# Reordering of the ScalarE work in the epilogue between the last batch and the Sinkhorn phase

A Trainium2 kernel in raw Bass, reviewed for correctness before it was run.

## The reference

~~~python
import numpy as np
import jax
import jax.numpy as jnp
def _softmax(x, axis=-1):
    return jax.nn.softmax(x, axis=axis)
def _gelu(x):
    return jax.nn.gelu(x, approximate=True)
def _silu(x):
    return jax.nn.silu(x)
def _sigmoid(x):
    return jax.nn.sigmoid(x)
def _layernorm(x, axis=-1, eps=1e-05):
    m = jnp.mean(x, axis=axis, keepdims=True)
    v = jnp.var(x, axis=axis, keepdims=True)
    return (x - m) / jnp.sqrt(v + eps)
def _scatter_add(tgt, idx, src, axis=0):
    return tgt.at[idx].add(src)
def _segment_sum(src, seg, n):
    return jax.ops.segment_sum(src, seg, n)
kernel_name = 'mk_xattn_ffn_d2_seqx_r8_ec6e37'
def setup_inputs(seed: int=0):
    np.random.seed(seed)
    _w = jnp.asarray
    def _rec_inputs():
        import jax
        import jax.numpy as jnp
        _rk = jax.random.key(seed)
        x = 0.0002417 + 0.9998 * jax.random.normal(jax.random.fold_in(_rk, 1), (4, 512, 128), jnp.float32)
        _lenS = 512 - jax.random.randint(jax.random.fold_in(_rk, 7), (4,), 0, max(1, 512 // 4) + 1, jnp.int32)
        _lenS2 = 154 - jax.random.randint(jax.random.fold_in(_rk, 8), (4,), 0, max(1, 154 // 4) + 1, jnp.int32)
        _ctx_1024P = jax.random.normal(jax.random.fold_in(_rk, 11), (4, 16, 128), jnp.float32)
        _ctx_1024c = jax.random.dirichlet(jax.random.fold_in(_rk, 511), 0.3 * jnp.ones((16,), jnp.float32), (4, 154))
        _ctx_1024t = jnp.einsum('bsk,bkd->bsd', _ctx_1024c, _ctx_1024P)
        _ctx_1024t = _ctx_1024t * jax.lax.rsqrt(jnp.mean(jnp.square(_ctx_1024t)) + 1e-12) * 0.953939
        ctx_1024 = 7.22013e-05 + 1.00017 * (_ctx_1024t + 0.3 * jax.random.normal(jax.random.fold_in(_rk, 611), (4, 154, 128), jnp.float32))
        _validS = jnp.arange(512)[None, :] < _lenS[:, None]
        _validS2 = jnp.arange(154)[None, :] < _lenS2[:, None]
        _causal = jnp.tril(jnp.ones((512, 512), dtype=bool))
        mask_BxS2_if0 = jnp.where(jnp.ones((4, 154), dtype=bool), 0, 1).astype(jnp.int32)
        return (x, ctx_1024, mask_BxS2_if0)
    x, ctx_1024, mask_BxS2_if0 = _rec_inputs()
    def _L0_xattn_setup():
        import jax, jax.numpy as jnp
        import numpy as np
        import math
        B, M, D, H, NK = (4, 256, 128, 16, 5)
        HD = D // H
        def _gather_pad0(x, idx):
            Bx, Hx, W, hd = x.shape
            valid = (idx >= 0) & (idx < W)
            idxc = jnp.clip(idx, 0, W - 1).reshape(Bx, Hx, -1)
            g = jnp.take_along_axis(x, idxc[..., None], axis=2)
            g = g.reshape(idx.shape + (hd,))
            return g * valid[..., None].astype(x.dtype)
        key = jax.random.key(seed)
        ks = jax.random.split(key, 9)
        w = lambda k, shape: jax.random.normal(k, shape, jnp.float32) * 0.02
        return {'k': jax.random.normal(ks[0], (B, M, D), jnp.float32), 'v': jax.random.normal(ks[1], (B, M, D), jnp.float32), 'q': jax.random.normal(ks[2], (B, M, D), jnp.float32), 'mask': jnp.zeros((B, M), jnp.int32), 'Wk': w(ks[3], (D, D)), 'bk': jnp.zeros((D,), jnp.float32), 'Wv': w(ks[4], (D, D)), 'bv': jnp.zeros((D,), jnp.float32), 'Wq': w(ks[5], (D, D)), 'bq': jnp.zeros((D,), jnp.float32), 'Woff': w(ks[6], (H * NK, D)), 'boff': jnp.zeros((H * NK,), jnp.float32), 'Wo': w(ks[7], (D, D)), 'bo': jnp.zeros((D,), jnp.float32)}
    _L0_xattn_all = _L0_xattn_setup()
    _L0_xattn_in = {k: v for k, v in _L0_xattn_all.items() if k in ('Wk', 'bk', 'Wv', 'bv', 'Wq', 'bq', 'Woff', 'boff', 'Wo', 'bo')}
    del _L0_xattn_all
    def _L0_ffn_setup():
        import jax, jax.numpy as jnp
        import numpy as np
        E = 32
        K = 4
        H = 128
        I = 96
        ROUTED_SCALING_FACTOR = 1.0
        key = jax.random.key(seed)
        k0, k1, k2, k3, k4, k5 = jax.random.split(key, 6)
        return {'hidden_states': jax.random.normal(k0, (1, 256, H), jnp.float32), 'gate_w': jax.random.normal(k1, (E, H), jnp.float32) * 0.02, 'w1': jax.random.normal(k2, (E, H, I), jnp.float32) * 0.02, 'w3': jax.random.normal(k3, (E, H, I), jnp.float32) * 0.02, 'w2': jax.random.normal(k4, (E, I, H), jnp.float32) * 0.02, 'e_bias': jax.random.normal(k5, (E,), jnp.float32) * 0.02}
    _L0_ffn_all = _L0_ffn_setup()
    _L0_ffn_in = {k: v for k, v in _L0_ffn_all.items() if k in ('gate_w', 'w1', 'w3', 'w2', 'e_bias')}
    del _L0_ffn_all
    def _L1_xattn_setup():
        import jax, jax.numpy as jnp
        import numpy as np
        DIM = 128
        NUM_HEADS = 16
        HEAD_DIM = DIM // NUM_HEADS
        LN_EPS = 1e-05
        key = jax.random.key(seed)
        ks = jax.random.split(key, 12)
        B, S = (2, 256)
        queries = jax.random.normal(ks[0], (B, S, DIM), dtype=jnp.float32)
        keys = jax.random.normal(ks[1], (B, S, DIM), dtype=jnp.float32)
        values = jax.random.normal(ks[2], (B, S, DIM), dtype=jnp.float32)
        scale = 1.0 / np.sqrt(DIM)
        Wq = jax.random.uniform(ks[3], (NUM_HEADS, DIM, HEAD_DIM), jnp.float32, -scale, scale)
        bq = jax.random.uniform(ks[4], (NUM_HEADS, HEAD_DIM), jnp.float32, -scale, scale)
        Wk = jax.random.uniform(ks[5], (NUM_HEADS, DIM, HEAD_DIM), jnp.float32, -scale, scale)
        bk = jax.random.uniform(ks[6], (NUM_HEADS, HEAD_DIM), jnp.float32, -scale, scale)
        Wv = jax.random.uniform(ks[7], (NUM_HEADS, DIM, HEAD_DIM), jnp.float32, -scale, scale)
        bv = jax.random.uniform(ks[8], (NUM_HEADS, HEAD_DIM), jnp.float32, -scale, scale)
        gamma = jnp.ones((DIM,), dtype=jnp.float32)
        beta = jnp.zeros((DIM,), dtype=jnp.float32)
        return {'queries': queries, 'keys': keys, 'values': values, 'Wq': Wq, 'bq': bq, 'Wk': Wk, 'bk': bk, 'Wv': Wv, 'bv': bv, 'gamma': gamma, 'beta': beta}
    _L1_xattn_all = _L1_xattn_setup()
    _L1_xattn_in = {k: v for k, v in _L1_xattn_all.items() if k in ('Wq', 'bq', 'Wk', 'bk', 'Wv', 'bv', 'gamma', 'beta')}
    del _L1_xattn_all
    def _L1_ffn_setup():
        import jax, jax.numpy as jnp
        import numpy as np
        EPS = 0.05
        N_ITERS = 20
        TOP_K = 2
        def _sinkhorn(cost, n_iters=N_ITERS, epsilon=EPS):
            la = cost / epsilon
            for _ in range(n_iters):
                la = la - jax.scipy.special.logsumexp(la, axis=-1, keepdims=True)
                la = la - jax.scipy.special.logsumexp(la, axis=-2, keepdims=True)
            return jnp.exp(la)
        key = jax.random.key(seed)
        k0, k1, k2, k3, k4 = jax.random.split(key, 5)
        B, T, D, F, E = (2, 256, 128, 512, 8)
        x = jax.random.normal(k0, (B, T, D), dtype=jnp.float32)
        gate_W = jax.random.normal(k1, (E, D), dtype=jnp.float32) * 0.02
        W_gate = jax.random.normal(k2, (E, F, D), dtype=jnp.float32) * 0.02
        W_up = jax.random.normal(k3, (E, F, D), dtype=jnp.float32) * 0.02
        W_down = jax.random.normal(k4, (E, D, F), dtype=jnp.float32) * 0.02
        return {'x': x, 'gate_W': gate_W, 'W_gate': W_gate, 'W_up': W_up, 'W_down': W_down}
    _L1_ffn_all = _L1_ffn_setup()
    _L1_ffn_in = {k: v for k, v in _L1_ffn_all.items() if k in ('gate_W', 'W_gate', 'W_up', 'W_down')}
    del _L1_ffn_all
    return {'x': x, 'ctx_1024': ctx_1024, 'mask_BxS2_if0': mask_BxS2_if0, 'L0_xattn_Wk': _L0_xattn_in['Wk'], 'L0_xattn_bk': _L0_xattn_in['bk'], 'L0_xattn_Wv': _L0_xattn_in['Wv'], 'L0_xattn_bv': _L0_xattn_in['bv'], 'L0_xattn_Wq': _L0_xattn_in['Wq'], 'L0_xattn_bq': _L0_xattn_in['bq'], 'L0_xattn_Woff': _L0_xattn_in['Woff'], 'L0_xattn_boff': _L0_xattn_in['boff'], 'L0_xattn_Wo': _L0_xattn_in['Wo'], 'L0_xattn_bo': _L0_xattn_in['bo'], 'L0_ffn_gate_w': _L0_ffn_in['gate_w'], 'L0_ffn_w1': _L0_ffn_in['w1'], 'L0_ffn_w3': _L0_ffn_in['w3'], 'L0_ffn_w2': _L0_ffn_in['w2'], 'L0_ffn_e_bias': _L0_ffn_in['e_bias'], 'L1_xattn_Wq': _L1_xattn_in['Wq'], 'L1_xattn_bq': _L1_xattn_in['bq'], 'L1_xattn_Wk': _L1_xattn_in['Wk'], 'L1_xattn_bk': _L1_xattn_in['bk'], 'L1_xattn_Wv': _L1_xattn_in['Wv'], 'L1_xattn_bv': _L1_xattn_in['bv'], 'L1_xattn_gamma': _L1_xattn_in['gamma'], 'L1_xattn_beta': _L1_xattn_in['beta'], 'L1_ffn_gate_W': _L1_ffn_in['gate_W'], 'L1_ffn_W_gate': _L1_ffn_in['W_gate'], 'L1_ffn_W_up': _L1_ffn_in['W_up'], 'L1_ffn_W_down': _L1_ffn_in['W_down']}
def reference(x, ctx_1024, mask_BxS2_if0, L0_xattn_Wk, L0_xattn_bk, L0_xattn_Wv, L0_xattn_bv, L0_xattn_Wq, L0_xattn_bq, L0_xattn_Woff, L0_xattn_boff, L0_xattn_Wo, L0_xattn_bo, L0_ffn_gate_w, L0_ffn_w1, L0_ffn_w3, L0_ffn_w2, L0_ffn_e_bias, L1_xattn_Wq, L1_xattn_bq, L1_xattn_Wk, L1_xattn_bk, L1_xattn_Wv, L1_xattn_bv, L1_xattn_gamma, L1_xattn_beta, L1_ffn_gate_W, L1_ffn_W_gate, L1_ffn_W_up, L1_ffn_W_down):
    import jax
    import jax.numpy as jnp
    def _L0_xattn_ref(k, v, q, mask, Wk, bk, Wv, bv, Wq, bq, Woff, boff, Wo, bo):
        import jax, jax.numpy as jnp
        import numpy as np
        import math
        B, M, D, H, NK = (4, 256, 128, 16, 5)
        HD = D // H
        def _gather_pad0(x, idx):
            Bx, Hx, W, hd = x.shape
            valid = (idx >= 0) & (idx < W)
            idxc = jnp.clip(idx, 0, W - 1).reshape(Bx, Hx, -1)
            g = jnp.take_along_axis(x, idxc[..., None], axis=2)
            g = g.reshape(idx.shape + (hd,))
            return g * valid[..., None].astype(x.dtype)
        Bq, Q, _ = q.shape
        key_len = k.shape[1]
        K = jnp.einsum('bmd,ed->bme', k, Wk) + bk
        V = jnp.einsum('bmd,ed->bme', v, Wv) + bv
        Qp = jnp.einsum('bqd,ed->bqe', q, Wq) + bq
        off = jnp.einsum('bqd,ed->bqe', Qp, Woff) + boff
        off = off.reshape(Bq, Q, H, NK).transpose(0, 2, 1, 3)
        Kh = K.reshape(Bq, key_len, H, HD).transpose(0, 2, 1, 3)
        Vh = V.reshape(Bq, key_len, H, HD).transpose(0, 2, 1, 3)
        Qh = Qp.reshape(Bq, Q, H, HD).transpose(0, 2, 1, 3)
        loc = jnp.arange(Q, dtype=jnp.float32)[:, None]
        left = -NK // 2
        ref = jnp.arange(left, NK + left, dtype=jnp.float32)
        sign_lens = (1 - mask).sum(-1).astype(jnp.float32) - 1.0
        loc_x = jnp.mod(ref + off + loc, sign_lens[:, None, None, None])
        xg = loc_x / (key_len - 1) * 2.0 - 1.0
        ix = ((xg + 1.0) * key_len - 1.0) / 2.0
        x0 = jnp.floor(ix)
        dx = ix - x0
        i0 = x0.astype(jnp.int32)
        i1 = i0 + 1
        w0 = (1.0 - dx)[..., None]
        w1 = dx[..., None]
        sk = 0.5 * (w0 * _gather_pad0(Kh, i0) + w1 * _gather_pad0(Kh, i1))
        sv = 0.5 * (w0 * _gather_pad0(Vh, i0) + w1 * _gather_pad0(Vh, i1))
        scores = jnp.einsum('bhqd,bhqkd->bhqk', Qh / math.sqrt(HD), sk)
        attn = jax.nn.softmax(scores, axis=-1)
        ctx = jnp.einsum('bhqk,bhqkd->bhqd', attn, sv)
        ctx = ctx.transpose(0, 2, 1, 3).reshape(Bq, Q, H * HD)
        return jnp.einsum('bqd,ed->bqe', ctx, Wo) + bo
    def _L0_ffn_ref(hidden_states, gate_w, w1, w3, w2, e_bias):
        import jax, jax.numpy as jnp
        import numpy as np
        E = 32
        K = 4
        H = 128
        I = 96
        ROUTED_SCALING_FACTOR = 1.0
        orig_shape = hidden_states.shape
        x = hidden_states.reshape(-1, orig_shape[-1])
        T = x.shape[0]
        router_logits = x @ gate_w.T
        scores = jax.nn.sigmoid(router_logits.astype(jnp.float32))
        _, topk_ids = jax.lax.top_k(scores + e_bias[None, :], K)
        topk_w = jnp.take_along_axis(scores, topk_ids, axis=1)
        topk_w = topk_w / jnp.sum(topk_w, axis=1, keepdims=True)
        combine = jnp.zeros((T, E), jnp.float32).at[jnp.arange(T)[:, None], topk_ids].add(topk_w)
        g = jnp.einsum('th,ehi->tei', x, w1)
        u = jnp.einsum('th,ehi->tei', x, w3)
        a = jax.nn.silu(g) * u * combine[:, :, None].astype(x.dtype)
        out = jnp.einsum('tei,eih->th', a, w2)
        out = out * ROUTED_SCALING_FACTOR
        return out.reshape(orig_shape)
    def _L1_xattn_ref(queries, keys, values, Wq, bq, Wk, bk, Wv, bv, gamma, beta):
        import jax, jax.numpy as jnp
        import numpy as np
        DIM = 128
        NUM_HEADS = 16
        HEAD_DIM = DIM // NUM_HEADS
        LN_EPS = 1e-05
        q = jnp.einsum('bsd,hdk->bhsk', queries, Wq) + bq[None, :, None, :]
        k = jnp.einsum('bsd,hdk->bhsk', keys, Wk) + bk[None, :, None, :]
        v = jnp.einsum('bsd,hdk->bhsk', values, Wv) + bv[None, :, None, :]
        scores = jnp.einsum('bhsk,bhtk->bhst', q, k) / jnp.sqrt(jnp.float32(HEAD_DIM))
        probs = jax.nn.softmax(scores, axis=-1)
        attended = jnp.einsum('bhst,bhtk->bhsk', probs, v)
        B, H, S, K = attended.shape
        attended = attended.transpose(0, 2, 1, 3).reshape(B, S, H * K)
        mean = jnp.mean(attended, axis=-1, keepdims=True)
        var = jnp.mean(jnp.square(attended - mean), axis=-1, keepdims=True)
        normed = (attended - mean) * jax.lax.rsqrt(var + LN_EPS)
        return normed * gamma + beta
    def _L1_ffn_ref(x, gate_W, W_gate, W_up, W_down):
        import jax, jax.numpy as jnp
        import numpy as np
        EPS = 0.05
        N_ITERS = 20
        TOP_K = 2
        def _sinkhorn(cost, n_iters=N_ITERS, epsilon=EPS):
            la = cost / epsilon
            for _ in range(n_iters):
                la = la - jax.scipy.special.logsumexp(la, axis=-1, keepdims=True)
                la = la - jax.scipy.special.logsumexp(la, axis=-2, keepdims=True)
            return jnp.exp(la)
        B, T, D = x.shape
        xf = x.reshape(B * T, D)
        logits = xf @ gate_W.T
        pi = _sinkhorn(-logits)
        _, top_idx = jax.lax.top_k(pi, TOP_K)
        g = jnp.einsum('nd,efd->enf', xf, W_gate)
        u = jnp.einsum('nd,efd->enf', xf, W_up)
        y = jnp.einsum('enf,edf->end', jax.nn.silu(g) * u, W_down)
        n_ar = jnp.arange(xf.shape[0])
        out = jnp.zeros_like(xf)
        for k in range(TOP_K):
            out = out + y[top_idx[:, k], n_ar] * pi[:, k:k + 1]
        return out.reshape(B, T, D)
    x = x + _L0_xattn_ref(ctx_1024, ctx_1024, _layernorm(x, axis=-1), mask_BxS2_if0, L0_xattn_Wk, L0_xattn_bk, L0_xattn_Wv, L0_xattn_bv, L0_xattn_Wq, L0_xattn_bq, L0_xattn_Woff, L0_xattn_boff, L0_xattn_Wo, L0_xattn_bo)
    x = x + _L0_ffn_ref(_layernorm(x, axis=-1), L0_ffn_gate_w, L0_ffn_w1, L0_ffn_w3, L0_ffn_w2, L0_ffn_e_bias)
    x = x + _L1_xattn_ref(_layernorm(x, axis=-1), ctx_1024, ctx_1024, L1_xattn_Wq, L1_xattn_bq, L1_xattn_Wk, L1_xattn_bk, L1_xattn_Wv, L1_xattn_bv, L1_xattn_gamma, L1_xattn_beta)
    x = x + _L1_ffn_ref(_layernorm(x, axis=-1), L1_ffn_gate_W, L1_ffn_W_gate, L1_ffn_W_up, L1_ffn_W_down)
    return x
_drawn_inputs = setup_inputs
def setup_inputs(seed=0):
    import zlib
    import numpy as np
    out = dict(_drawn_inputs(seed))
    spreads = {'L0_xattn_bk': (0.0, 0.8),
     'L0_xattn_bv': (0.0, 0.8),
     'L0_xattn_bq': (0.0, 0.8),
     'L0_xattn_boff': (0.0, 0.8),
     'L0_xattn_bo': (0.0, 0.1),
     'L1_xattn_gamma': (1.0, 0.2),
     'L1_xattn_beta': (0.0, 0.1)}
    factors = {'L0_xattn_Wk': 8.0,
     'L0_xattn_Wv': 4.98,
     'L0_xattn_Wq': 8.0,
     'L0_xattn_Woff': 8.0,
     'L0_xattn_Wo': 3.868,
     'L0_ffn_gate_w': 8.0,
     'L0_ffn_w1': 8.0,
     'L0_ffn_w3': 8.0,
     'L0_ffn_w2': 8.0,
     'L0_ffn_e_bias': 8.0,
     'L1_xattn_bq': 6.292,
     'L1_xattn_bk': 64.0,
     'L1_ffn_gate_W': 64.0,
     'L1_ffn_W_gate': 64.0,
     'L1_ffn_W_up': 64.0,
     'L1_ffn_W_down': 64.0}
    for name, (base, spread) in spreads.items():
        noise = np.random.default_rng([zlib.crc32(name.encode()), seed]).standard_normal(out[name].shape)
        drawn = base * np.exp(spread * noise) if base else spread * noise
        out[name] = jnp.asarray(drawn.astype(out[name].dtype))
    for name, factor in factors.items():
        out[name] = (out[name] * factor).astype(out[name].dtype)
    return out
~~~

## The kernel before

This version deadlocked:

~~~text
DeadlockException: Deadlock detected!
simulate(): machine quiescent with 53 timeline(s) still parked — deadlock:
  core 0 I-10034: parked on DeviceAcquire { device: Engine { engine: PE, component: WAIT_STAGE }, role: OTHER, parts: DeviceParts { mask: 65535, mode: 0 } }
  core 0 I-10034: parked on SemWait { wait: SyncWait { sync_type: semaphore, id: 119, ant_name: Some("xn_ready"), wait_mode: sem_ge_imm, wait_value: Some(2), wait_reg: None }, receive_overhead_ns: 29 }
  core 0 I-10035: parked on DeviceAcquire { device: Engine { engine: PE, component: WAIT_STAGE }, role: OTHER, parts: DeviceParts { mask: 65535, mode: 0 } }
  core 0 I-10036: parked on DeviceAcquire { device: Engine { engine: PE, component: WAIT_STAGE }, role: OTHER, parts: DeviceParts { mask: 65535, mode: 0 } }
  core 0 I-10037: parked on DeviceAcquire { device: Engine { engine: PE, component: WAIT_STAGE }, role: OTHER, parts: DeviceParts { mask: 65535, mode: 0 } }
  core 0 I-10039: parked on DeviceAcquire { device: Engine { engine: PE, component: WAIT_STAGE }, role: OTHER, parts: DeviceParts { mask: 65535, mode: 0 } }
  core 0 I-10040: parked on DeviceAcquire { device: Engine { engine: PE, component: WAIT_STAGE }, role: OTHER, parts: DeviceParts { mask: 65535, mode: 0 } }
  core 0 I-10041: parked on DeviceAcquire { device: Engine { engine: PE, component: WAIT_STAGE }, role: OTHER, parts: DeviceParts { mask: 65535, mode: 0 } }
[cut]
~~~

Parts that the change does not touch are left out, as marked.

~~~python
import math
from contextlib import ExitStack
import concourse.bass as bass
from concourse import mybir
F32 = mybir.dt.float32
F32R = mybir.dt.float32r
BF16 = mybir.dt.bfloat16
I32 = mybir.dt.int32
U32 = mybir.dt.uint32
ALU = mybir.AluOpType
ACT = mybir.ActivationFunctionType
AX_X = mybir.AxisListType.X
P = 128
B, S, D = 4, 512, 128
M = 154
H, HD = 16, 8
NK = 5
QT = S // P
GH = 4
NG = H // GH
HK = H * NK
CW = 162
# ... lines 23 to 26 left out
SINK = 20
EPS = 1e-5
EXP_FLOOR = -87.33654
NT = B * QT
# ... lines 31 to 42 left out
def seq_kernel(nc, a, out):
    ctx = ExitStack()
    with ctx:
        def sb(name, shape, dt=F32, where=ctx):
            return where.enter_context(nc.sbuf_tensor(name, shape, dt))
        def sem(name):
            return ctx.enter_context(nc.semaphore(name))
        PS = ctx.enter_context(nc.psum_tensor("PS", [P, 8, 512], F32))
# ... lines 51 to 79 left out
        XR = sb("XR", [P, NT, D])
# ... lines 81 to 83 left out
        CST = sb("CST", [P, NT, E1])
        XI = sb("XI", [P, QT, D])
        XX = sb("XX", [P, 2 * QT, D])
# ... lines 87 to 249 left out
        INV_SQRT = 1.0 / math.sqrt(HD)
# ... lines 251 to 353 left out
                        if n == 5:
                            c.link(pool.tensor_tensor(part[:, 0:1], part[:, 0:1], part[:, 4:5], ALU.add))
                    pool.tensor_copy(ctok[:, :, g * GH * HD:(g + 1) * GH * HD],
                                     part[:, 0].rearrange("p (t c) -> p t c", t=QT)).then_inc(s["ctok_pool"], 1)
                    pool.wait_ge(s["ctok_pool"], g + 1)
            def split_queries():
                c = Steps(pool, s["split_step"])
                for g in range(NG):
                    pool.wait_ge(s["q1_ev"], g + 1)
                    c.link(pool.tensor_scalar(qhi[:, g % 2, :], qhi[:, g % 2, :].bitcast(F32), pcol[:, 3:4], None, ALU.mult))
                    pool.tensor_tensor(qf[:, g, :], qtmp[:, g, :], qhi[:, g % 2, :].bitcast(F32), ALU.add)\
                        .then_inc(s["qf_ready"], 1)
            def keep(slot):
                pool.tensor_tensor(XR[:, bass.ds(slot * QT, QT), :], XX[:, QT:],
                                   beta[:].unsqueeze(1).to_broadcast([P, QT, D]), ALU.add).then_inc(s["kept"], 1)
            def add_attention(slot, n):
                pool.wait_ge(s["att_normed"], n)
                pool.tensor_tensor(att[:], att[:], gamma[:].unsqueeze(1).to_broadcast([P, QT, D]), ALU.mult)\
                    .then_inc(s["gamma_step"], 1)
                pool.wait_ge(s["gamma_step"], n)
                rows = bass.ds(slot * QT, QT)
                pool.tensor_tensor(XR[:, rows, :], XR[:, rows, :], att[:], ALU.add).then_inc(s["x3_ready"], 1)
            def split_weights(loaded, split, weights):
                pool.wait_ge(loaded, 48)
                for n, (high, low, raw) in enumerate(weights):
                    pool.tensor_copy(high[:], raw[:]).then_inc(split, 1)
                    pool.wait_ge(split, 2 * n + 1)
                    pool.tensor_tensor(low[:], raw[:], high[:].bitcast(F32), ALU.subtract).then_inc(split, 1)
            prepare()
            finish_turn(pool, "pool")
            pool.wait_ge(late_consts_in, 16 * N_LATE)
            pool.tensor_copy(ident3b[:], ident3[:]).then_inc(consts_made, 1)
            combine()
            prepare()
            finish_turn(pool, "pool")
            def turn_of_loop(b, more):
                tail_of_previous()
                keep(b)
                add_attention(b - 1, 1)
                combine()
                split_queries()
                if more:
                    prepare()
                finish_turn(pool, "pool")
            with pool.Fori(1, B - 1) as b:
                turn_of_loop(b, True)
            turn_of_loop(B - 1, False)
            tail_of_previous()
            keep(0)
            add_attention(B - 1, 1)
            split_queries()
            pool.wait_ge(s["kept"], 1)
            add_attention(0, 2)
            finish_turn(pool, "pool")
            pool.tensor_copy(xhall[:], XT3[:]).then_inc(x_split, 1)
            pool.wait_ge(x_split, 1)
            pool.tensor_tensor(xlall[:], XT3[:], xhall[:].bitcast(F32), ALU.subtract).then_inc(x_split, 1)
            split_weights(experts1_in, experts1_split, ((wg1h, wg1l, wg1r), (wu1h, wu1l, wu1r), (wd1h, wd1l, wd1r)))
            with pool.Fori(0, B // 2) as b:
                for n in range(2 * C1):
                    pool.wait_ge(s["hhi_ready"], n + 1)
                    if n >= 3:
                        pool.wait_ge(s["d_ps"], n - 2)
                    pool.tensor_tensor(hlo[:, n % 3, :], hh[:, n % 2, :], hhi[:, n % 3, :].bitcast(F32), ALU.subtract)\
                        .then_inc(s["hlo_ready"], 1)
                finish_turn(pool, "pool")
        def act_ffn(act, chunks, between):
            for j in range(chunks):
                act.wait_ge(s["g_in"], j + 1)
                if j >= 2:
                    act.wait_ge(s["h_ready"], j - 1)
                act.activation(sg[:, j % 2, :], PS[:, 0, :], ACT.Silu).then_inc(s["sg_ready"], 1)
                between(j)
            act.wait_ge(s["acc_ps"], 1)
            act.copy(yT[:], PS[:, 3, :]).then_inc(s["yT_ready"], 1)
        @block.scalar
        def _(act):
            def deviation(n, tiles=slice(0, 2 * QT)):
                act.wait_ge(s["ln_var"], n)
                act.activation(std[:, tiles], var[:, tiles], ACT.Sqrt).then_inc(s["ln_std"], 1)
            def turned(n, dst, bank):
                act.wait_ge(s["xnT_ps"], n)
                act.copy(dst[:], PS[:, bank, :]).then_inc(s["xnT_ready"], 1)
            def sampling(prev, slot):
                for n in range(NG * NK + 1):
                    if prev and n in DEVIATIONS:
                        i = DEVIATIONS.index(n)
                        deviation(i + 1, slice(QT, 2 * QT) if i == 0 else slice(0, QT))
                    if n < NG * NK:
                        act.wait_ge(s["bc_a"], n + 1)
                        if n >= 1:
                            act.wait_ge(s["oh_a"], n)
                        act.copy(cbc[:, 0:2, :], PS[:, 0:2, :]).then_inc(s["ev_a"], 1)
                        act.wait_ge(s["bc_b"], n + 1)
                        if n >= 1:
                            act.wait_ge(s["oh_b"], n)
                        act.copy(cbc[:, 2:4, :], PS[:, 2:4, :]).then_inc(s["ev_b"], 1)
                    if n >= 1:
                        act.wait_ge(s["g_ps"], n)
                        if n >= 3:
                            act.wait_ge(s["pt_ps"], n - 2)
                        act.copy(gs[:, (n - 1) % 2, :], PS[:, 5 + (n - 1) % 2, :]).then_inc(s["g_ev"], 1)
                    if n > NK and n % NK == 2:
                        g = n // NK - 1
                        act.wait_ge(s["sc_in"], g + 1)
                        act.activation(ee[:], sc[:], ACT.Exp, scale=0.5 * INV_SQRT).then_inc(s["sc_exp"], 1)
                if prev:
                    keys()
                    turned(1, pnT, 4)
                    finished(slot, 2)
                    values()
                act.wait_ge(s["sc_in"], NG)
                act.activation(ee[:], sc[:], ACT.Exp, scale=0.5 * INV_SQRT).then_inc(s["sc_exp"], 1)
                if prev:
                    queries(range(2))
                    act.wait_ge(s["cost_read"], 1)
                act.wait_ge(s["ctxT_ps"], 1)
                act.mul(ctxT[:], PS[:, 0, :], 0.5).then_inc(s["ctxT_ready"], 1)
                if prev:
                    queries(range(2, NG))
            def finished(slot, n):
                act.wait_ge(s["xnT_ps"], n)
                act.copy(XT3[:, bass.ds(slot * S, S)], PS[:, 0, :])
                act.copy(yT[:], PS[:, 0, :]).then_inc(s["xnT_ready"], 1)
            def keys():
                for g in range(NG):
                    act.wait_ge(s["k1_ps"], 2 * (g // 2) + 2)
                    src = PS[:, K_BANK[g], (g % 2) * 256:(g % 2) * 256 + M]
                    act.activation(ktmp[:, g, :], src, ACT.Identity, bias=bqk1[:, 1, g:g + 1])
                    act.activation(khi[:, g, :], src, ACT.Identity, bias=bqk1[:, 1, g:g + 1]).then_inc(s["k1_ev"], 1)
            def values():
                act.wait_ge(s["v1_ps"], 1)
                act.copy(V1[:], PS[:, 5, :])
                for j in range(GH):
                    r = slice(32 * j, 32 * j + 32)
                    last = act.copy(V2d[r, :, r], PS[r, 6, :].rearrange("p (g j c) -> p g j c", g=NG, j=GH)[:, :, j, :])
                last.then_inc(s["v1_ready"], 1)
            def queries(groups):
                for g in groups:
                    act.wait_ge(s["q1_ps"], g + 1)
                    if g >= 2:
                        act.wait_ge(s["qf_ready"], g - 1)
                    act.activation(qtmp[:, g, :], PS[:, 4 + g, :], ACT.Identity, bias=bqk1[:, 0, g:g + 1])
                    act.activation(qhi[:, g % 2, :], PS[:, 4 + g, :], ACT.Identity, bias=bqk1[:, 0, g:g + 1])\
                       .then_inc(s["q1_ev"], 1)
            def attend(j):
                g, part = (j - S_SLOT) // 3, (j - S_SLOT) % 3
                if j >= S_SLOT and g < NG and part == 0:
                    if g >= 1:
                        act.wait_ge(s["ot_ps"], g)
                    act.wait_ge(s["s_b"], g + 1)
                    act.activation(Ex[:, 2:4, :], PS[:, 6:8, :], ACT.Exp, scale=INV_SQRT).then_inc(s["e_b"], 1)
                    act.wait_ge(s["s_c"], g + 1)
                    act.activation(Ex2[:], PS[:, 5, :], ACT.Exp, scale=INV_SQRT).then_inc(s["e_c"], 1)
                if j >= S_SLOT and g < NG and part == 1:
                    act.wait_ge(s["s_a"], g + 1)
                    act.activation(Ex[:, 0:2, :], PS[:, 6:8, :], ACT.Exp, scale=INV_SQRT).then_inc(s["e_a"], 1)
            def prepare(j, ln, turns):
                if j == NORM_SLOT:
                    deviation(ln + 1, slice(0, QT))
                if j == TURN_SLOT:
                    turned(turns + 1, xnT, 4)
                if j == Q_SLOT:
                    act.wait_ge(s["q_ps"], 1)
                    act.activation(qT[:], PS[:, 4, :], ACT.Identity, bias=bcol[:, 0:1]).then_inc(s["qT_ready"], 1)
            def batch(prev, more=True, slot=None):
                norms, turns = (4, 3) if prev else (1, 1)
                def between(j):
                    if j == 0:
                        act.wait_ge(s["cbT_ps"], 1)
                        act.copy(cbT[:], PS[0:96, 3, :].bitcast(BF16)[:, 0:S]).then_inc(s["cbT_ready"], 1)
                    if prev:
                        attend(j)
                    if more:
                        prepare(j, norms, turns)
                sampling(prev, slot)
                deviation(norms, slice(0, QT))
                turned(turns, xnT, 0)
                act.copy(xhi[:], PS[:, 0, :]).then_inc(s["xhi_ready"], 1)
                act.wait_ge(s["lg_ps"], 1)
                act.activation(rsc[:], PS[:, 1, 0:QT * E0].rearrange("p (t e) -> p t e", t=QT), ACT.Sigmoid)\
                   .then_inc(s["score_in"], 1)
                act_ffn(act, C0, between)
                finish_turn(act, "act")
            act.wait_ge(consts_in, 16 * N_CONSTS)
            for j in range(C0):
                prepare(j, 0, 0)
            act.wait_ge(experts0_in, 48)
            act.copy(wg0h[:], wg0r[:]).then_inc(experts0_split, 1)
            act.copy(wu0h[:], wu0r[:]).then_inc(experts0_split, 1)
            finish_turn(act, "act")
            act.wait_ge(late_consts_in, 16 * N_LATE)
            batch(False)
            with act.Fori(1, B - 1) as b:
                batch(True, slot=b - 1)
            batch(True, False, B - 2)
            deviation(1, slice(QT, 2 * QT))
            keys()
            turned(1, pnT, 4)
            values()
            queries(range(NG))
            deviation(2, slice(0, QT))
            deviation(3, slice(0, QT))
            finished(B - 1, 2)
            for j in range(-1, S_SLOT + 3 * NG + 1):
                attend(j)
            deviation(4, slice(0, QT))
            deviation(5, slice(0, QT))
            finished(0, 3)
            finish_turn(act, "act")
            act.preload_act_table_set("natural_log_exp_and_others")
            for it in range(SINK):
                act.wait_ge(sk_row_in, it + 1)
                act.activation(sE[:], sR[:], ACT.Exp).then_inc(sk_row_exp, 1)
                act.wait_ge(sk_col_in, it + 1)
                act.activation(sG[:], sQ[:], ACT.Exp).then_inc(sk_col_exp, 1)
                if it == SINK - 1:
                    act.wait_ge(sk_row_sum, 1)
                    act.activation(srow[:, 2, :], srow[:, 1, :], ACT.Ln).then_inc(sk_row_ln, 1)
                act.wait_ge(sk_col_sum, it + 1)
                act.activation(scol[:, 2, :], PS[:, 2, 0:E1], ACT.Ln).then_inc(sk_col_ln, 1)
            act.wait_ge(sk_row_in, SINK + 1)
            act.activation(sE[:], sR[:], ACT.Exp).then_inc(sk_row_exp, 1)
            for b in range(B):
                act.wait_ge(w3_ps, b + 1)
                act.copy(wTall[:, b * S:(b + 1) * S], PS[0:96, 3 + b, :].bitcast(BF16)[:, 0:S]).then_inc(w3_used, 1)
            act.wait_ge(w3_used, B)
            def high_part(n):
                act.wait_ge(s["h_ready"], n + 1)
                if n >= 3:
                    act.wait_ge(s["d_ps"], n - 2)
                act.copy(hhi[:, n % 3, :], hh[:, n % 2, :]).then_inc(s["hhi_ready"], 1)
            def result(i):
                act.wait_ge(s["d_ps"], (i + 1) * C1)
                if i:
                    act.wait_ge(s["yt_ps"], i)
                act.copy(yT[:], PS[:, 3 + i, :]).then_inc(s["yT_ready"], 1)
            with act.Fori(0, B // 2) as b:
                for n in range(2 * C1):
                    act.wait_ge(s["g_in"], n + 1)
                    if n >= 2:
                        act.wait_ge(s["h_used"], n - 1)
                        act.wait_ge(s["h_ready"], n - 1)
                    act.activation(sg[:, n % 2, :], PS[:, 0, :], ACT.Silu).then_inc(s["sg_ready"], 1)
                    if n >= 1:
                        high_part(n - 1)
                    if n == C1 + 3:
                        result(0)
                high_part(2 * C1 - 1)
                result(1)
                finish_turn(act, "act")
        def dve_ffn(dve, chunks, between):
            for j in range(chunks):
                dve.wait_ge(s["sg_ready"], j + 1)
                dve.wait_ge(s["gu_ps"], j + 1)
                dve.tensor_tensor(sg[:, j % 2, :], sg[:, j % 2, :], PS[:, 1, :], ALU.mult).then_inc(s["h_used"], 1)
                dve.wait_ge(s["h_used"], j + 1)
                if j >= 2:
                    dve.wait_ge(s["d_ps"], j - 1)
                dve.tensor_tensor(hh[:, j % 2, :], sg[:, j % 2, :], PS[:, 2, :], ALU.mult).then_inc(s["h_ready"], 1)
                between(j)
        @block.vector
        def _(dve):
            dve.wait_ge(consts_in, 16 * N_CONSTS)
            dve.wait_ge(setup_pool, 7)
            def norm_stats(c, src, tiles):
                for t in tiles:
                    last = dve.bn_stats(st[:, t, :], src[:, t, :])
                c.link(last)
                for t in tiles:
                    last = dve.bn_aggr(mv[:, t, :], st[:, t, :])
                c.link(last)
                r = slice(tiles[0], tiles[-1] + 1)
                dve.tensor_scalar(var[:, r], mv[:, r, 1], EPS, None, ALU.add).then_inc(s["ln_var"], 1)
            def norm_apply(c, src, dst, tiles, n):
                r = slice(tiles[0], tiles[-1] + 1)
                dve.wait_ge(s["ln_std"], n)
                c.link(dve.reciprocal(rstd[:, r], std[:, r]))
                for t in tiles:
                    last = dve.tensor_scalar(dst[:, t, :], src[:, t, :], mv[:, t, 0:1], rstd[:, t:t + 1],
                                             ALU.subtract, ALU.mult)
                return last
            def prepare(c, j, ln):
                length, minus_length, rlength = len3[:, 1:2], len3[:, 2:3], len3[:, 3:4]
                if j == NORM_SLOT:
                    dve.wait_ge(s["next_in"], 48)
                    norm_stats(c, XI, range(QT))
                if j == NORM_SLOT + 1:
                    norm_apply(c, XI, xn, range(QT), ln + 1).then_inc(s["xn_ready"], 1)
                if j == TURN_SLOT:
                    c.link(dve.tensor_copy(mskf[:], mski[:]))
                    c.link(dve.reduce_sum(len3[:, 0:1], mskf[:], AX_X))
                    c.tick(dve.tensor_scalar(len3[:, 1:2], len3[:, 0:1], -1.0, float(M - 1), ALU.mult, ALU.add))
                    c.link(dve.tensor_scalar(len3[:, 2:3], len3[:, 0:1], float(M - 1), None, ALU.subtract))
                    c.link(dve.reciprocal(len3[:, 3:4], len3[:, 1:2]))
                if j == QT_SLOT:
                    dve.wait_ge(s["q_ps"], 2)
                    dve.tensor_copy(qhg[:].rearrange("p g t e -> p t g e"),
                                    PS[:, 4, :].rearrange("p (t g e) -> p t g e", t=QT, g=NG)).then_inc(s["qhg_ready"], 1)
                if j == OFF_SLOT:
                    dve.wait_ge(s["off_ps"], 1)
                    dve.tensor_scalar(v0[:], PS[0:HK, 4, :], bcol[0:HK, 1:2], pcol[0:HK, 2:3], ALU.add, ALU.add)\
                       .then_inc(s["off_read"], 1)
                    dve.wait_ge(s["off_read"], 1)
                    c.link(dve.tensor_tensor(v0[:], v0[:], locrow[:], ALU.add))
                if j == OFF_SLOT + 1:
                    c.link(dve.tensor_scalar(vi[:], v0[:], rlength, None, ALU.mult))
                    c.link(dve.scalar_tensor_tensor(out=v0[:], in0=vi[:], scalar=minus_length, in1=v0[:], op0=ALU.mult, op1=ALU.add))
                if j == OFF_SLOT + 2:
                    c.link(dve.tensor_scalar(v1[:], v0[:], rlength, 0.0, ALU.mult, ALU.is_lt))
                    c.link(dve.scalar_tensor_tensor(out=v0[:], in0=v1[:], scalar=length, in1=v0[:], op0=ALU.mult, op1=ALU.add))
                if j == OFF_SLOT + 3:
                    c.link(dve.tensor_scalar(v0[:], v0[:], float(M) / (M - 1), -0.5, ALU.mult, ALU.add))
                    c.link(dve.tensor_copy(vi[:], v0[:]))
                if j == OFF_SLOT + 4:
                    c.link(dve.tensor_tensor(dxf[:], vi[:], v0[:], ALU.is_gt))
                    c.link(dve.tensor_tensor(v1[:], vi[:], dxf[:], ALU.subtract))
                if j == OFF_SLOT + 5:
                    c.tick(dve.tensor_scalar(ibf[:], v1[:], 1.0, None, ALU.add))
                    dve.tensor_tensor(dxf[:], v0[:], v1[:], ALU.subtract).then_inc(s["off_ready"], 1)
                for i in range(2):
                    if j == TABLE_SLOTS[i]:
                        dve.wait_ge(s["tab_ps"], i + 1)
                        if i:
                            dve.wait_ge(s["tab_split"], 1)
                        t4 = tabf[:].rearrange("p (h v s c) -> p v h s c", h=H, v=2, s=2)
                        ps = PS[:, 4, :].rearrange("p (n v h c) -> p n v h c", n=2, v=2, h=H)
                        dve.tensor_copy(t4[:, :, :, 0, :], ps[:, 0]).then_inc(s["tab_f"], 1)
                        dve.wait_ge(s["tab_f"], 2 * i + 1)
                        dve.tensor_tensor(t4[:, :, :, 1, :], ps[:, 1], t4[:, :, :, 0, :], ALU.subtract).then_inc(s["tab_f"], 1)
                if j == DX_SLOT:
                    dve.wait_ge(s["tab_ready"], 1)
                    for h in range(GH):
                        r = slice(32 * h, 32 * h + 32)
                        for p in range(3):
                            c.tick(dve.tensor_copy(T2[r, p, :, r], T1[r, p, 1, :].rearrange("p (g h c) -> p g h c", g=NG, h=GH)[:, :, h, :]))
                    dve.wait_ge(s["dxT_ps"], 1)
                    for g in range(NG):
                        src = PS[:, 4, 0:QT * HK].rearrange("p (t h k) -> p k t h", t=QT, k=NK)[:, :, :, g * GH:(g + 1) * GH]
                        last = dve.tensor_copy(dxg[:, g].rearrange("p k (t h) -> p k t h", t=QT), src)
                    last.then_inc(s["dxg_ready"], 1)
            def attention_normed(c, n):
                norm_apply(c, att, att, range(QT), n).then_inc(s["att_normed"], 1)
            def residual_stats(c, slot, n):
                dve.wait_ge(s["x3_ready"], n)
                norm_stats(c, XR[:, bass.ds(slot * QT, QT), :], range(QT))
            def residual_normed(c, slot, n):
                norm_apply(c, XR[:, bass.ds(slot * QT, QT), :], xn, range(QT), n).then_inc(s["xn_ready"], 1)
            def costs(c, slot, n):
                dve.wait_ge(s["cost_out"], n)
                dve.tensor_scalar(CST[:, bass.ds(slot * QT, QT), :], PS[:, 1, 0:QT * E1].rearrange("p (t e) -> p t e", t=QT),
                                  -20.0, None, ALU.mult).then_inc(s["cost_read"], 1)
            def sampling(c, prev, slot):
                if prev:
                    norm_stats(c, XX, range(QT, 2 * QT))
                def weigh(g):
                    c.link(dve.reduce_sum(pkr[:].rearrange("p k s q -> p (k s q)"),
                                          pk[:].rearrange("p k s q c -> p (k s q) c"), AX_X))
                    c.link(dve.tensor_tensor(sc[:], pkr[:, :, 1, :], dxg[:, g], ALU.mult))
                    c.link(dve.tensor_tensor(sc[:], sc[:], pkr[:, :, 0, :], ALU.add))
                    c.link(dve.reduce_max(sm[:, 0, :], sc[:].rearrange("p k q -> p q k"), AX_X))
                    dve.tensor_tensor(sc[:], sc[:], sm[:, 0, :].unsqueeze(1).to_broadcast([P, NK, QT * GH]),
                                      ALU.subtract).then_inc(s["sc_in"], 1)
                def weights(g):
                    dve.wait_ge(s["sc_exp"], g + 1)
                    w = coef[:, g % 2]
                    c.link(dve.reduce_sum(sm[:, 1, :], ee[:].rearrange("p k q -> p q k"), AX_X))
                    c.link(dve.reciprocal(sm[:, 2, :], sm[:, 1, :]))
                    if g >= 2:
                        dve.wait_ge(s["vw_ready"], g - 1)
                    c.link(dve.tensor_tensor(w[:, :, 0, :], ee[:],
                                             sm[:, 2, :].unsqueeze(1).to_broadcast([P, NK, QT * GH]), ALU.mult))
                    dve.tensor_tensor(w[:, :, 1, :], w[:, :, 0, :], dxg[:, g], ALU.mult).then_inc(s["coef_ready"], 1)
                def combine_last():
                    g = NG - 1
                    dve.wait_ge(s["coef_ready"], NG)
                    w = coef[:, g % 2].rearrange("p k s q -> p (k s q)").unsqueeze(2).to_broadcast([P, NK * 2 * QT * GH, HD])
                    v = vv[g % 2][:].rearrange("p k s q c -> p (k s q) c")
                    c.link(dve.tensor_tensor(v, v, w, ALU.mult))
                    dve.reduce_sum(ctok[:, :, g * GH * HD:(g + 1) * GH * HD],
                                   vv[g % 2][:].rearrange("p k s (t j) c -> p t (j c) (k s)", t=QT), AX_X)\
                       .then_inc(s["ctok_ready"], 1)
                for n in range(NG * NK + 2):
                    if n < NG * NK:
                        dve.wait_ge(s["ev_a"], n + 1)
                        if n >= 2:
                            dve.wait_ge(s["g_ps"], n - 1)
                        dve.tensor_scalar(oh1[:, n % 2, 0:2, :], cbc[:, 0:2, :], pcol[:, 0:1], None, ALU.is_equal)\
                           .then_inc(s["oh_a"], 1)
                        dve.wait_ge(s["bc_c"], n + 1)
                        dve.tensor_scalar(oh2[:, n % 2, :], PS[:, 4, :], pcol[:, 1:2], None, ALU.is_equal)\
                           .then_inc(s["oh_c"], 1)
                        dve.wait_ge(s["ev_b"], n + 1)
                        dve.tensor_scalar(oh1[:, n % 2, 2:4, :], cbc[:, 2:4, :], pcol[:, 0:1], None, ALU.is_equal)\
                           .then_inc(s["oh_b"], 1)
                    if n == 1 and prev:
                        norm_apply(c, XX, xn, range(QT, 2 * QT), 1).then_inc(s["xn_ready"], 1)
                    if n == 2 and prev:
                        norm_stats(c, att, range(QT))
                    if n == 5 and prev:
                        attention_normed(c, 2)
                    if n == 9 and prev:
                        residual_stats(c, slot, 1)
                    if n == 12 and prev:
# ... lines 758 to 1017 left out
        def _(pe):
# ... lines 1019 to 1078 left out
            def sampling(prev):
# ... lines 1080 to 1133 left out
                if prev:
                    values()
                    pe.wait_ge(s["pt_used"], NG * NK)
                    queries()
                    logits(2)
                    pe.wait_ge(s["cost_read"], 1)
# ... lines 1140 to 1159 left out
            def values():
# ... lines 1161 to 1164 left out
                pe.matmul(PS[:, 6, :], vtail[:, 1, :], bv1[:], start=False, stop=True).then_inc(s["v1_ps"], 1)
            def queries():
                pe.wait_ge(s["xnT_ready"], 1)
                for g in range(NG):
# ... lines 1169 to 1267 left out
            values()
            queries()
            turn(2, 0, 0)
            logits(2)
# ... lines 1272 to 1340 left out
N_CONSTS, N_LATE = 12, 15
K_BANK = [3, 3, 2, 2]
MX_SLOT, MX_PER, S_SLOT = -1, 3, 6
NORM_SLOT, TURN_SLOT, Q_SLOT, QT_SLOT, OFF_SLOT, TABLE_SLOTS, DX_SLOT = 6, 8, 10, 11, 13, (14, 16), 19
DEVIATIONS = (1, 4, 11)
SLOT = lambda b, i: 3 - 3 * b if i else 1 + b
MAX_UNITS = []
# ... lines 1348 to 1353 left out
_OUTS = [((B, S, D), "float32")]
def _layout(x, ctx_1024, mask_BxS2_if0, **w):
# ... lines 1356 to 1364 left out
    a["ident3"] = np.tile(np.eye(32, dtype=f), (3, 1))
# ... lines 1366 to 1373 left out
    a["locrow"] = np.tile(np.arange(S, dtype=f), (HK, 1))
    a["erow"] = np.tile(np.arange(32, dtype=f), (P, 1))
    a["lower"] = np.tile(np.tril(np.ones((E1, E1), f), -1).reshape(1, -1), (P, 1))
# ... lines 1377 to 1380 left out
    a["vtail"] = np.stack([np.tile(v[:, P + n:P + n + 32], (1, GH)) for n in range(2)], 1)
# ... lines 1382 to 1400 left out
    a["gamma"] = np.tile(w["L1_xattn_gamma"][None], (P, 1))
    a["beta"] = np.tile(w["L1_xattn_beta"][None], (P, 1))
    a["gw0"] = w["L0_ffn_gate_w"].T
    a["eb0"] = np.tile(w["L0_ffn_e_bias"][None], (P, 1))
# ... lines 1405 to 1417 left out
def kernel(**inputs):
# ... lines 1419 to 1423 left out
    aps = {k: nc.dram_tensor("in_" + k, m.shape, mybir.dt.from_np(m.dtype), kind="ExternalInput").ap()
           for k, m in arrays.items()}
    out = nc.dram_tensor("out_0", _OUTS[0][0], F32, kind="ExternalOutput").ap()
# ... lines 1427 to 1430 left out
~~~

## The change

After the last full batch, the epilogue must finish two residuals: slot `B - 1`, whose attention is already done, and slot 0, whose attention still has to run. ScalarE supplies the standard deviations for the layer norms, evacuates keys, values and queries from PSUM, and copies the transposed results. The change has ScalarE serve the second and third deviations before it evacuates the queries. Pool can then add the attention of slot `B - 1` before it turns to splitting the queries, which is the order the loop body already has.

~~~diff
--- before.py
+++ after.py
@@ -550,11 +550,11 @@
             deviation(1, slice(QT, 2 * QT))
             keys()
             turned(1, pnT, 4)
             values()
-            queries(range(NG))
             deviation(2, slice(0, QT))
             deviation(3, slice(0, QT))
+            queries(range(NG))
             finished(B - 1, 2)
             for j in range(-1, S_SLOT + 3 * NG + 1):
                 attend(j)
             deviation(4, slice(0, QT))
~~~

## The check

The check is the build for the chip, then a run in the instruction-level simulator with its race detector on. The run must end, and the outputs must be finite and agree with the reference within bounds. The ways it can end:

A. it passes
B. a data race: two accesses to the same memory (SBUF, PSUM or DRAM) that nothing orders, a PSUM bank conflict among them
C. a semaphore race: a wait that different increments can meet, or an increment or clear that is not ordered with a wait and can change what the wait sees
D. deadlock or hang: instructions wait on each other for ever, whether the build finds the cycle, the simulator stops, or the run times out
E. NaN or inf turns up in an output or on the way
F. wrong values: finite, but they differ from the reference by more than the check allows
G. a read of memory that was never written or still holds another tile's data, or an access out of bounds
H. the build refuses the kernel: no space, an operand or instruction that the hardware rules do not allow, or a check of the builder such as low-precision accumulation
I. the chip stops the program with an error

## The review, before the run

**Cause of the old hang.** The old epilogue has a cycle in the code shown.
- ScalarE runs `queries(range(NG))`. At g = 2 it stops at `act.wait_ge(s["qf_ready"], g - 1)`, which needs `qf_ready` ≥ 1.
- Only `split_queries()` increments `qf_ready`, and Pool calls it after `add_attention(B - 1, 1)`.
- That call starts with `pool.wait_ge(s["att_normed"], n)`, and `attention_normed` on VectorE waits for `ln_std` ≥ 2.
- The second `ln_std` comes from `deviation(2, ...)`, which stood after `queries` on ScalarE.

TensorE has issued its query matmuls by then and stands in `turn(2, 0, 0)` at `xn_ready` ≥ 2. That is the wait in the dump.

**New order, traced.**
1. `deviation(1)`, `keys()`, `turned(1, pnT, 4)` and `values()` keep their places.
2. `deviation(2)` needs `ln_var` 2, the statistics of `att`, which was written in the previous turn.
3. `ln_std` 2 releases `att_normed` 1. Pool then does the gamma product and `x3_ready` 1, and VectorE's `residual_stats` gives `ln_var` 3.
4. `deviation(3)` gives `ln_std` 3, and `residual_normed` gives `xn_ready` 2. No link of this chain visible here needs `q1_ev` or `qf_ready`.
5. `queries`: g = 0 and 1 run freely. By then Pool has finished `add_attention`, so it sits in `split_queries` and answers `q1_ev` 1 with `qf_ready` 1. Groups 2 and 3 follow.
6. `finished(B - 1, 2)` needs `xnT_ps` 2 from `turn(2, 0, 0)`, which `xn_ready` 2 has released. `logits(2)` and `costs` follow.

**Counts.** The move changes no count. `ln_std` still reaches 5, `q1_ev` and `qf_ready` reach 4, and `xnT_ready` reaches 3. Each keeps its single producing engine, so no wait can be met by a different increment.

**PSUM.** `queries` reads banks 4 to 7. It can now overlap `turn(2, 0, 0)`, which used to come strictly later, but that turn writes bank 0. Bank 4 is released by `turned(1, pnT, 4)`. Banks 5 and 6 are read by `values()`, still ahead of `queries` on ScalarE. `logits(2)` uses bank 1 and should wait for `finished`, so it stays after the query reads. The later score writes to banks 5 to 7 should wait for the finished evacuation.

**SBUF.** `qhi` has two halves. The rewrite at g = 2 waits for `qf_ready` 1, after Pool's last read of half 0. `qtmp` has one row per group.

`var[:, 0:QT]` is rewritten for `ln_var` 3 only after `x3_ready` 1, hence after `deviation(2)` read it. `std[:, 0:QT]` is rewritten by `deviation(3)` after VectorE took its reciprocal for `att`. `att` is scaled in place only after `att_normed`. If both touch the same tiles, `xn` gets a second write whose guard against the first transpose is hidden, but the move does not touch it.

**Rest of the epilogue.** `kept` is waited for before `add_attention(0, 2)`. `deviation(4)`, `deviation(5)` and `finished(0, 3)` match `att_normed` 2, `x3_ready` 2 and `xnT_ps` 3. Slot order agrees with `SLOT`: batches 0, 1, 2, 3 lie in slots 1, 2, 3, 0.

**Loop.** Deviations come at n = 1, 4, 11 against VectorE's n = 0, 2, 9, and Pool adds attention before `combine()` and `split_queries()`. No cycle shows there.

**Numerics.** No operand, scale or dtype changes.

**Least trust.** The hidden VectorE and TensorE epilogue deserves the least trust. If VectorE entered the attention work before `costs` while TensorE waited for `cost_read`, a second cycle would appear. The earlier run never got past this point, so everything after it, the Sinkhorn phase and the second FFN included, is unproven for this version.

A 66%, B 8%, C 3%, D 12%, E 2%, F 6%, G 2%, H 1%, I 0%.

Forecast: A.

## The result

The version passed the check.

## Why

**The cycle that was cut.** The code orders below are those of the version that deadlocked.
- ScalarE: `values()`, `queries(range(NG))`, then `deviation(2, slice(0, QT))`.
- Pool: `keep(0)`, `add_attention(B - 1, 1)`, then `split_queries()`.
- VectorE: `attention_normed` starts in `norm_apply` with `dve.wait_ge(s["ln_std"], n)` and increments `att_normed` only afterwards.

Inside `queries`, g = 0 and g = 1 need no `qf_ready`. At g = 2, `act.wait_ge(s["qf_ready"], g - 1)` asks for 1.

The holder of that increment is `split_queries()`. It stands on Pool behind `add_attention`, which waits for `att_normed` 1. VectorE gives that only after `ln_std` 2, and its holder, `deviation(2, ...)`, stood on ScalarE behind the blocked `queries`. Three engines therefore waited in a ring.

The dump fits: TensorE is parked on `xn_ready` with wait value 2, a later product of the same chain. The dump is cut, so the ScalarE and Pool waits are read from the code, and VectorE's from its helpers and the loop's call `attention_normed(c, 2)`, since its epilogue is left out. The change alters nothing but this order, and the run then ended; that pair of runs decides it.

**Why the new order has no ring.** `deviation(2)` and `deviation(3)` now precede `queries`.
- `ln_std` 2 gives `att_normed` 1.
- Pool finishes `add_attention(B - 1, 1)` and increments `x3_ready`.
- `residual_stats` waits for `x3_ready` and gives `ln_var` 3, so `deviation(3)` runs.
- Pool is then in `split_queries()` and answers each `q1_ev`.

No visible step before `deviation(3)` needs a query.

**Shared buffers.**
- `var[:, 0:QT]` is rewritten for the third norm after `x3_ready` 1, which follows `ln_std` 2, so `deviation(2)` has already read it.
- `std[:, 0:QT]` is rewritten by `deviation(3)` after `ln_var` 3. On VectorE that comes after the reciprocal for `att`.
- `xn` gets its second write in `residual_normed`, after `ln_std` 3. That write goes to `xn[:, 0:QT]`, and the first transpose reads the other tiles, so the two share no bytes.
- `qhi` has two halves; the rewrite at g = 2 waits for `qf_ready` 1, the end of Pool's use of half 0.
- In PSUM, `queries` reads banks 4 to 7 and `finished` reads bank 0. Banks 4, 5 and 6 are read earlier on ScalarE by `turned` and `values()`.

**Small slips, all not run.**
- With the new ScalarE order, putting `split_queries()` before `add_attention(B - 1, 1)` on Pool would close another ring. Pool would wait for `q1_ev` 1 from `queries`. ScalarE would stand earlier, in `deviation(3)`, waiting for `ln_var` 3, which needs `x3_ready` from the `add_attention` that Pool had not reached.
- Moving `deviation(2)` alone ahead of `queries` should be enough to break the old ring, because Pool's `add_attention(B - 1, 1)` needs no more than `ln_std` 2.
- Dropping the `qf_ready` wait would let g = 2 overwrite `qhi` half 0 under Pool.

**Not settled.** The epilogue of VectorE is left out above, as are the producer of `xnT_ps` and all of TensorE's epilogue but the calls `values()`, `queries()`, `turn(2, 0, 0)` and `logits(2)`. That the lines left out agree with this order rests on the pass, not on lines that can be quoted. No run separates the effect of `deviation(2)` from that of `deviation(3)`.

## On a chip

No chip run is shown. The page "PSUM — Partial Sum Buffer" of the Trainium skill says that two engines on one bank and quadrant at once give an error status and mostly wrong data, so the TensorE writes that can now overlap the query reads must stay off banks 4 to 7. The visible code reads the turned result from bank 0, and the rest of that order rests on the simulator pass.

## The review in hindsight

The forecast was right. The deciding step was to follow `qf_ready` back from ScalarE through Pool's `add_attention` and VectorE's `ln_std` to the `deviation(2, ...)` behind the blocked call, and then to trace the new order forward until Pool "answers `q1_ev` 1 with `qf_ready` 1".

One statement was too weak. The review said that `xn` "gets a second write whose guard against the first transpose is hidden, but the move does not touch it". In this epilogue no guard is needed: `residual_normed` writes `xn[:, 0:QT]`, and the first transpose reads the other tiles. The two are ordered all the same: `residual_normed` waits for `ln_std` 3, `deviation(3)` supplies it, and `deviation(3)` comes after `turned(1, pnT, 4)`, which waits for `xnT_ps` 1. The increment of `xnT_ps` and VectorE's epilogue call of `residual_normed`, with its count, lie in lines left out.

The review also placed TensorE in `turn(2, 0, 0)` from a cut dump. The code and the later pass support that place, but the dump names the engine, the semaphore and its value, not the call. The second cycle that the review named, part of its 12% for a hang, lay in the omitted VectorE and TensorE lines, where a reader could not have closed it.

## What to carry to other kernels

When one engine evacuates groups through a two-deep buffer, its wait for the consumer starts at the third group, so whatever the producing engine itself must supply for that consumer's earlier work has to come before that point in its stream. When a call is moved in one engine's stream, write out the order of every engine that shares its semaphores and follow each wait to its holder. Check an epilogue on its own: here the loop body already had the deviations before the queries, and the hand-written tail did not.
